# A change to a kernel

A Trainium2 kernel in raw Bass. Each change is traced through the code before it is run; then its result is given, and at the end why.

## The inputs

From the reference program:

~~~python
kernel_name = 'mk_decoder_preln_d1_seqx_r4_3bfc90'
~~~

The reference program's inputs, by name, type and shape:

~~~text
x: float32 [8, 256, 256]
ctx_1024: float32 [8, 256, 256]
L0_attn_in_proj_w: float32 [1160, 256]
L0_attn_conv_w: float32 [640, 4]
L0_attn_conv_b: float32 [640]
L0_attn_dt_bias: float32 [8]
L0_attn_A_log: float32 [8]
L0_attn_D: float32 [8]
L0_attn_ssm_norm_w: float32 [512]
L0_attn_out_proj_w: float32 [256, 512]
L0_attn_rms_w: float32 [256]
L0_attn_fc1_w: float32 [2048, 256]
L0_attn_fc2_w: float32 [256, 1024]
L0_xattn_igate_w: float32 [4, 768]
L0_xattn_igate_b: float32 [4]
L0_xattn_fgate_w: float32 [4, 768]
L0_xattn_fgate_b: float32 [4]
L0_xattn_out_w: float32 [256]
L0_ffn_w_gate: float32 [704, 256]
L0_ffn_w_up: float32 [704, 256]
L0_ffn_w_down: float32 [256, 704]
~~~

## The kernel

This version passes the check below. Parts that the changes do not touch are left out, as marked.

~~~python
from contextlib import ExitStack
import concourse.bass as bass
from concourse import mybir
F32 = mybir.dt.float32
I32 = mybir.dt.int32
BF16 = mybir.dt.bfloat16
ALU = mybir.AluOpType
ACT = mybir.ActivationFunctionType
AX = mybir.AxisListType
P = 128
B, S, D = 8, 256, 256
C = S // P
T = B * C
KD = D // P
DI = 2 * D
NH, HD, NS = 8, 64, 64
CONV = 4
NCH = (DI + 2 * NS) // P
DIN = 2 * DI + 2 * NS + NH
HM = 4 * D
KM = HM // P
# ... lines 22 to 27 stand in the diff
SHRINK = 1.0 - 2.0 ** -22
MASKED = -1e30
LEAD = 4
COUNTS = {
    "project": ("x_in0 x_in1 ln_stats ln_mv ln_ve ln_rstd u_ready u_saved u_read uT_ps uT_ready uT_used xbc_ps "
        "xpad_ready conv_step conv_ready silu_ready xsT_ps xs_saved z_ps z_saved dt_ps dt_saved g_ps g_saved"),
# ... lines 34 to 43 stand in the diff
}
class Shared:
    pass
def row(buf, i):
    return buf[:, bass.ds(i, 1), :].rearrange("p o c -> p (o c)")
def inner(ap, n):
    return ap.unsqueeze(len(ap.shape)).to_broadcast([*ap.shape, n])
def middle(ap, n):
    return ap.unsqueeze(1).to_broadcast([ap.shape[0], n, ap.shape[1]])
def carry(eng, m):
    eng.sem_inc(m.carried, 1)
def pipeline(eng, units, stages):
    depth = max(lag for _, lag in stages)
    loops = (units - depth) // 2
    def peeled(s):
        for stage, lag in stages:
            if 0 <= s - lag < units:
                stage(s - lag, (s - lag) % 2)
    for s in range(depth):
        peeled(s)
    if loops:
        with eng.Fori(0, loops) as j:
            for q in range(2):
                for stage, lag in stages:
                    stage(2 * j + (depth + q - lag), (depth + q - lag) % 2)
    for s in range(depth + 2 * loops, units + depth):
        peeled(s)
def build(nc, a, out, stop=None):
    ctx = ExitStack()
    with ctx:
        scope = [ctx]
        def sb(name, shape, dt=F32):
            return scope[-1].enter_context(nc.sbuf_tensor(name, shape, dt))
        def plain(names):
            return {n: ctx.enter_context(nc.semaphore(n)) for n in names.split()}
# ... lines 79 to 82 left out
        ps = ctx.enter_context(nc.psum_tensor("ps", [P, 8, 512], F32))
        bank = [ps[:, k, :] for k in range(8)]
        m = Shared()
        m.nc, m.a, m.out, m.sb, m.plain, m.bank, m.ps = nc, a, out, sb, plain, bank, ps
        m.to_raise = []
        m.counts = {phase: counting(names) for phase, names in COUNTS.items()}
# ... lines 89 to 100 left out
        m.gate_kv = sb("gate_kv", [P, KD, 2 * XH])
        m.gate_b = sb("gate_b", [P, 2 * XH])
        m.out_w = sb("out_w", [P, D])
        m.ident = sb("ident", [P, P])
        m.le = sb("le", [P, P])
        m.gt = sb("gt", [P, P])
        m.causal = sb("causal", [P, 3, P])
        m.ident_h = sb("ident_h", [P, P], BF16)
# ... lines 109 to 115 stand in the diff
                scope.append(inner_scope)
                for fn in fns:
                    if isinstance(fn, tuple):
                        phase(*fn)
                    else:
                        fn(m)
                scope.pop()
        def allot_mamba(m):
            m.zs = sb("zs", [P, T, DI])
            m.xs = sb("xs", [P, T, DI])
            m.scores = sb("scores", [P, B, 3 * P])
            m.dt_raw = sb("dt_raw", [P, T, NH])
            m.dt = sb("dt", [P, T, NH])
            m.da = sb("da", [P, T, NH])
            m.decay_to_end = sb("decay_to_end", [P, T, NH])
            m.decay_from_start = sb("decay_from_start", [P, T, NH])
        def allot_mlstm(m):
# ... lines 133 to 153 stand in the diff
    with nc.Block() as block:
        @block.sync
        def _(sp):
            sp.dma_start(m.out.rearrange("t p d -> p t d"), m.x_res[:]).then_inc(s["dumped"], 16)
            sp.wait_ge(s["dumped"], 16)
def dump_u(m):
    nc = m.nc
    s = m.plain("dumped added")
    with nc.Block() as block:
        @block.vector
        def _(dve):
            dve.tensor_tensor(m.x_res[:], m.x_res[:], m.u_res[:], ALU.add).then_inc(s["added"], 1)
        @block.sync
        def _(sp):
            sp.wait_ge(s["added"], 1)
            sp.dma_start(m.out.rearrange("t p d -> p t d"), m.x_res[:]).then_inc(s["dumped"], 16)
            sp.wait_ge(s["dumped"], 16)
def load(m):
# ... lines 172 to 177 left out
    with nc.Block() as block:
        @block.tensor
        def _(pe):
            for count in m.to_raise:
                pe.sem_inc(count, LEAD)
        @block.sync
        def _(sp):
            for dst, name in WEIGHTS:
                sp.dma_start(dst[:], a[name]).then_inc(s["weights_in"], 16)
        @block.gpsimd
        def _(pool):
# ... lines 189 to 196 left out
            pool.memset(m.minus_one[:], -1.0).then_inc(s["filled"], 1)
# ... lines 198 to 213 left out
        def _(dve):
            dve.wait_ge(s["weights_in"], 16 * len(WEIGHTS))
            for k in range(DI // P):
                dve.tensor_scalar(m.w_out[:, k, :], m.w_out[:, k, :], m.norm_w[:, k:k + 1], None, ALU.mult)
            for k in range(KD):
                dve.tensor_scalar(m.w_fc1[:, k, :], m.w_fc1[:, k, :], m.rms_w[:, k:k + 1], None, ALU.mult)
            dve.tensor_tensor(m.gate_kv[:], m.gate_w[:, KD:2 * KD, :], m.gate_w[:, 2 * KD:, :], ALU.add)
def project(m):
    nc, sb, bank = m.nc, m.sb, m.bank
# ... lines 223 to 238 left out
    with nc.Block() as block:
        @block.sync
        def _(sp):
            src = m.a["x"].rearrange("(t p) d -> p t d", p=P)
            with sp.Fori(0, B // 2) as j:
                for p in range(2):
                    sp.wait_ge(x_in[p], LEAD + 16 * j)
                    tiles = bass.ds((2 * j + p) * C, C)
                    sp.dma_start(m.x_res[:, tiles, :], src[:, tiles, :]).then_inc(x_in[p], 16)
        @block.vector
        def _(dve):
# ... lines 250 to 268 left out
            def convolve(b, p):
                for k, ch in enumerate(ORDER):
# ... lines 271 to 275 left out
                    for t in range(1, CONV):
                        dve.wait_ge(s["conv_step"], LEAD + (CONV - 1) * n + t)
                        ins = dve.scalar_tensor_tensor(conv[:, r, :], xpad[:, r, t:t + S], m.conv_w[:, ch, t:t + 1],
                                                       conv[:, r, :], ALU.mult, ALU.add)
                        ins.then_inc(s["conv_step"] if t < CONV - 1 else s["conv_ready"], 1)
            def scores(b, p):
                dve.wait_ge(s["g_ps"], LEAD + b + 1)
                dve.tensor_tensor(row(m.scores, b), bank[6][:, 0:3 * P],
                                  m.causal[:].rearrange("p k t -> p (k t)"), ALU.mult).then_inc(s["g_saved"], 1)
# ... lines 285 to 291 left out
        def _(pool):
            def rstds(b, p):
                pool.wait_ge(s["ln_mv"], LEAD + b + 1)
                carry(pool, m)
                pool.tensor_scalar(ve[:, p, :], mv[:, p, :, 1], LN_EPS, None, ALU.add).then_inc(s["ln_ve"], 1)
                pool.wait_ge(s["ln_ve"], LEAD + b + 1)
                pool.tensor_tensor(rstd[:, p, :], ve[:, p, :], m.minus_half[:, 0:C], ALU.pow).then_inc(s["ln_rstd"], 1)
            def keep(b, p):
                pool.wait_ge(s["u_ready"], LEAD + b + 1)
                pool.tensor_copy(m.u_res[:, bass.ds(C * b, C), :], u_st[:, p, :, :]).then_inc(s["u_saved"], 1)
            pipeline(pool, B, [(rstds, 0), (keep, 1)])
        @block.tensor
        def _(pe):
# ... lines 305 to 312 left out
            def channels(b, p):
                pe.wait_ge(s["uT_ready"], LEAD + b + 1)
                for k, ch in enumerate(ORDER):
                    n, r = NCH * b + k, (NCH * p + k) % 2
                    pe.wait_ge(s["xpad_ready"], LEAD + n - 1)
                    w0 = DI + ch * P
# ... lines 319 to 400 left out
    nc, sb, bank = m.nc, m.sb, m.bank
# ... lines 402 to 408 left out
        def _(dve):
            steps = softplus_steps(dve, s["ts_dve"], s["ts_act"], flat(m.dt), flat(m.dt_raw), work, 1.0)
            dve.wait_ge(s["ts_act"], 2)
            dve.tensor_scalar(neg_a[:], neg_a[:], -1.0, None, ALU.mult).then_inc(s["ts_dve"], 1)
            dve.wait_ge(s["ts_dve"], steps + 1)
            dve.tensor_tensor(m.da[:], m.dt[:], middle(neg_a[:], T), ALU.mult).then_inc(s["ts_dve"], 1)
            m.da_at = steps + 2
        @block.tensor
        def _(pe):
            pe.wait_ge(s["ts_dve"], m.da_at)
            pe.matmul(bank[0][:, 0:W], m.gt[:], flat(m.da), start=True, stop=True)
            pe.matmul(bank[1][:, 0:W], m.le[:], flat(m.da), start=True, stop=True).then_inc(s["ts_pe"], 1)
        @block.scalar
        def _(act):
            act.wait_ge(s["ts_dve"], 1)
            act.activation(work[1][:], work[0][:], ACT.Exp, scale=-1.0).then_inc(s["ts_act"], 1)
            act.activation(neg_a[:], m.head_c[:, 1, :], ACT.Exp).then_inc(s["ts_act"], 1)
            act.wait_ge(s["ts_pe"], 1)
            act.activation(flat(m.decay_to_end), bank[0][:, 0:W], ACT.Exp)
            act.activation(flat(m.decay_from_start), bank[1][:, 0:W], ACT.Exp)
def softplus_steps(dve, done, exp_done, out, x, work, sign, before=0):
    absx, e, s2, acc = (w[:] for w in work)
    n = 0
    def step(ins):
        nonlocal n
        n += 1
        ins.then_inc(done, 1)
        dve.wait_ge(done, before + n)
# ... lines 437 to 452 left out
def scan(m):
    nc, sb, bank = m.nc, m.sb, m.bank
# ... lines 455 to 469 left out
    heads = lambda ap: ap.rearrange("p (h c) -> p h c", h=NH)
    with nc.Block() as block:
# ... lines 472 to 503 left out
        def _(pe):
# ... lines 505 to 512 left out
            def turn(b, p, c):
                n = C * b + c
                pe.wait_ge(s["yg_ready"], LEAD + n + 1)
                pe.wait_ge(s["ygT_ready"], LEAD + n)
                for k in range(DI // P):
                    last = pe.transpose(bank[5][:, k * P:(k + 1) * P], yg[:, p, c, k * P:(k + 1) * P], m.ident[:])
                last.then_inc(s["ygT_ps"], 1)
# ... lines 520 to 555 left out
        def _(act):
# ... lines 557 to 563 left out
            def squares(b, p, c):
# ... lines 565 to 571 left out
            def turned(b, c):
# ... lines 573 to 575 left out
                act.activation(ygT[:, c, :], bank[5][:], ACT.Copy).then_inc(s["ygT_ready"], 1)
# ... lines 577 to 592 left out
            def turned_xn(b, p):
                act.wait_ge(s["xnT_ps"], LEAD + b + 1)
                carry(act, m)
                act.activation(row(m.xnT, b), bank[7][:], ACT.Copy).then_inc(s["xnT_ready"], 1)
# ... lines 597 to 601 left out
        def _(dve):
            def inputs(b, p):
# ... lines 604 to 609 left out
                dve.tensor_tensor(heads(edtx[:, p, :]), heads(dtx[:, p, 0, :]),
                                  inner(row(m.decay_to_end, C * b), HD), ALU.mult).then_inc(s["edtx_ready"], 1)
# ... lines 612 to 617 left out
            def outputs(b, p, c):
# ... lines 619 to 624 left out
                if c == 1:
# ... lines 626 to 628 left out
                    dve.tensor_tensor(here, here, other, ALU.add).then_inc(s["y_sum2"], 1)
                    dve.wait_ge(s["y_sum2"], LEAD + b + 1)
                    other = here
                dve.tensor_tensor(here, bank[2 + c][:], other, ALU.add).then_inc(s["y_sum"], 1)
                dve.wait_ge(s["y_sum"], LEAD + n + 1)
                dve.tensor_tensor(yg[:, p, c, :], yg[:, p, c, :], row(m.zs, n), ALU.mult).then_inc(s["yg_ready"], 1)
            def sums(b, p):
# ... lines 636 to 645 left out
class Quantiser:
    def __init__(self, dve, done, name, sb, width, lifted=None):
# ... lines 648 to 653 left out
        self.scale = sb(f"{name}_scale", [P, self.nb])
        self.inv = sb(f"{name}_inv", [P, self.nb])
    STEPS = 9
    STEPS_AWAY = 8
    def step(self, k, unit, x):
# ... lines 659 to 661 left out
        v, g, amax, scale, inv = self.v[:], self.g[:], self.amax[:], self.scale[:], self.inv[:]
# ... lines 663 to 669 left out
        elif k == 1:
            dve.tensor_scalar(scale, amax, 1.0 / 6.0, 1e-12, ALU.mult, ALU.max).then_inc(done, 1)
        elif k == 2:
            dve.reciprocal(inv, scale).then_inc(done, 1)
# ... lines 674 to 679 left out
        elif k == 6:
            if away:
                dve.wait_ge(self.lifted, LEAD + unit + 1)
            dve.scalar_tensor_tensor(v, g, self.lift, v, ALU.add, ALU.add).then_inc(done, 1)
        elif k == 7:
# ... lines 685 to 746 stand in the diff
    gate = sb("gate", [P, 2, 2 * S])
    hid = sb("hid", [P, 2, KM, S])
    st = sb("q_st6", [P, C, 6])
    mv = sb("q_mv", [P, C, 2])
    ve = sb("q_ve", [P, C])
    rstd = sb("q_rstd", [P, C])
    q = sb("q", [P, C, D])
# ... lines 754 to 763 stand in the diff
            pipeline(sp, B, [(load_k, 0)])
        @block.tensor
        def _(pe):
            def fc1(b, pair):
                n, r = PAIRS * b + pair, pair % 2
                pe.wait_ge(s["hid_ready"], LEAD + n - 1)
                for half, base in ((0, 0), (2, HM)):
                    for i in range(2):
                        col = base + (2 * pair + i) * P
                        for kk in range(KD):
                            last = pe.matmul(bank[half + r][:, i * S:(i + 1) * S], m.w_fc1[:, kk, col:col + P],
# ... lines 775 to 780 stand in the diff
                    for k in range(KM):
                        last = pe.matmul(bank[4 + c][:, 0:D], hid[:, p, k, c * P:(c + 1) * P], m.w_fc2[:, k, :],
                                         start=(k == 0), stop=(k == KM - 1))
                    last.then_inc(s["fc2_ps"], 1)
            def turn_q(b, p):
                pe.wait_ge(s["q_ready"], LEAD + b + 1)
                pe.wait_ge(s["qT_kept"], LEAD + b)
                for k in range(KD):
# ... lines 789 to 792 left out
            def gates(b, p):
# ... lines 794 to 796 left out
                for c in range(C):
                    for k in range(KD):
                        pe.matmul(bank[7][:, c * 2 * XH:(c + 1) * 2 * XH], qT[:, k * S + c * P:k * S + (c + 1) * P],
                                  m.gate_w[:, k, :], start=(k == 0), stop=False)
                    for k in range(KD):
                        last = pe.matmul(bank[7][:, c * 2 * XH:(c + 1) * 2 * XH], kT[:, p, k, c * P:(c + 1) * P],
                                         m.gate_kv[:, k, :], start=False, stop=(k == KD - 1))
                last.then_inc(s["gates_ps"], 1)
            pipeline(pe, B, [
                (lambda b, p: fc1(b, 0), 0), (lambda b, p: fc1(b, 1), 0), (turn_q, 2), (lambda b, p: fc1(b, 2), 0),
# ... lines 807 to 812 stand in the diff
                act.wait_ge(s["hid_ready"], LEAD + n - 1)
                act.activation(gate[:, r, :], bank[2 + r][:], ACT.Silu).then_inc(s["gate_ready"], 1)
            def turned_q(b, p):
                act.wait_ge(s["qT_ps"], LEAD + b + 1)
                act.wait_ge(s["gates_ps"], LEAD + b)
                act.activation(qT[:], bank[6][:], ACT.Copy).then_inc(s["qT_ready"], 1)
                act.activation(row(m.xnT, b), bank[6][:], ACT.Copy).then_inc(s["qT_kept"], 1)
            pipeline(act, B, [
                (lambda b, p: silu(b, 0), 0), (lambda b, p: silu(b, 1), 0), (turned_q, 2),
                (lambda b, p: silu(b, 2), 0), (lambda b, p: silu(b, 3), 0)])
        @block.gpsimd
        def _(pool):
            def rstds(b, p):
                pool.wait_ge(s["q_mv_ready"], LEAD + b + 1)
                carry(pool, m)
                pool.tensor_scalar(ve[:], mv[:, :, 1], LN_EPS, None, ALU.add).then_inc(s["q_ve_ready"], 1)
                pool.wait_ge(s["q_ve_ready"], LEAD + b + 1)
                pool.tensor_tensor(rstd[:], ve[:], m.minus_half[:, 0:C], ALU.pow).then_inc(s["q_rstd_ready"], 1)
            def add_mamba(b, p):
                here = bass.ds(C * b, C)
                pool.tensor_tensor(m.x_res[:, here, :], m.x_res[:, here, :], m.u_res[:, here, :], ALU.add)\
                    .then_inc(s["x_u"], 1)
            pipeline(pool, B, [(add_mamba, 0), (rstds, 1)])
        @block.vector
        def _(dve):
            def hidden(b, p, pair):
                n, r = PAIRS * b + pair, pair % 2
                dve.wait_ge(s["gate_ready"], LEAD + n + 1)
                if pair == 0:
                    dve.wait_ge(s["fc2_ps"], LEAD + C * (b - 1))
                dve.tensor_tensor(hid[:, p, 2 * pair:2 * pair + 2, :].rearrange("p k t -> p (k t)"), bank[r][:],
                                  gate[:, r, :], ALU.mult).then_inc(s["hid_ready"], 1)
            def residual(b, p):
                dve.wait_ge(s["x_u"], LEAD + b + 1)
                for c in range(C):
                    n = C * b + c
                    dve.wait_ge(s["fc2_ps"], LEAD + n + 1)
                    dve.tensor_tensor(row(m.x_res, n), row(m.x_res, n), bank[4 + c][:, 0:D], ALU.add)\
                       .then_inc(s["x1_ready"], 1)
                dve.wait_ge(s["x1_ready"], LEAD + C * (b + 1))
# ... lines 853 to 855 left out
                last.then_inc(s["q_stats"], 1)
                dve.wait_ge(s["q_stats"], LEAD + b + 1)
# ... lines 858 to 860 left out
                last.then_inc(s["q_mv_ready"], 1)
            def gate_rows(b, p):
                dve.wait_ge(s["gates_ps"], LEAD + b + 1)
                dve.tensor_tensor(m.graw[:, bass.ds(C * b, C), :],
                                  bank[7][:, 0:C * 2 * XH].rearrange("p (c g) -> p c g", c=C),
                                  middle(m.gate_b[:], C), ALU.add).then_inc(s["gates_saved"], 1)
            def norm(b, p):
                dve.wait_ge(s["q_rstd_ready"], LEAD + b + 1)
                dve.wait_ge(s["qT_ps"], LEAD + b)
                for c in range(C):
# ... lines 871 to 890 stand in the diff
        @block.gpsimd
        def _(pool):
            pool.memset(ones[:], 1.0).then_inc(s["gt_ones"], 1)
        @block.vector
        def _(dve):
            for c in range(C):
                dve.tensor_copy(split(fg)[:, c], by_chunk(XH)[:, c])
                last = dve.tensor_copy(split(ig)[:, c], by_chunk(0)[:, c])
            last.then_inc(s["gt_dve"], 1)
            dve.wait_ge(s["gt_dve"], 1)
            n = 1 + softplus_steps(dve, s["gt_dve"], s["gt_act"], lf[:], fg[:].rearrange("p c r -> p (c r)"), work, -1.0, 1)
            m.lf_at = n
            def step(ins):
                nonlocal n
                n += 1
                ins.then_inc(s["gt_dve"], 1)
                dve.wait_ge(s["gt_dve"], n)
            dve.wait_ge(s["gt_pe"], 1)
            dve.tensor_copy(igT[:], bank[0][0:ROWS, 0:S])
            step(dve.tensor_copy(lfT[:], bank[1][0:ROWS, 0:S]))
            dve.wait_ge(s["gt_ones"], 1)
            step(dve.tensor_tensor_scan(cs[:], ones[:], lfT[:], 0.0, ALU.mult, ALU.add))
# ... lines 913 to 921 stand in the diff
        @block.scalar
# ... lines 923 to 934 stand in the diff
            pe.wait_ge(s["gt_dve"], m.lf_at)
            for c in range(C):
# ... lines 937 to 951 stand in the diff
    w1 = sb("w1", [P, 2, XH, P])
    den = sb("den", [P, 2, C * XH])
    h = sb("h", [P, 2, C * XH, XD])
    sq = sb("sq", [P, C * XH, XD])
    mu = sb("mu", [P, C * XH])
    var = sb("var", [P, 2, C * XH])
    rv = sb("rv", [P, 2, C * XH])
# ... lines 959 to 964 stand in the diff
        @block.sync
        def _(sp):
            def loads(b, p):
                sp.wait_ge(s["qk_ps"], LEAD + C * (b - 1))
# ... lines 969 to 983 stand in the diff
                    last = pe.matmul(bank[par][:].rearrange("p (k t) -> p k t", k=2)[:, :, 0:P], m.ident_h[:],
                                     middle(m.masked_h[:], 2), start=False, stop=True, skip_group_check=True)
                last.then_inc(s["arg0_ps"], 1)
                pe.wait_ge(s["w1_exp"], LEAD + b)
                for par in range(2):
                    pe.matmul(bank[2][:, par * S:(par + 1) * S].rearrange("p (k t) -> p k t", k=2), m.minus_one[:],
                              r[:, par, :, P:S], start=(par == 0), stop=False, skip_group_check=True)
# ... lines 991 to 1019 stand in the diff
                for c, (w, src_ps, done) in enumerate(((w0, s["arg0_ps"], s["w0_exp"]), (w1, s["arg1_ps"], s["w1_exp"]))):
                    act.wait_ge(s["num_ps"], LEAD + b - 1)
                    act.wait_ge(src_ps, LEAD + b + 1)
                    carry(act, m)
                    width = S - c * P
                    for i in range(XH):
                        par, k = i // 2, i % 2
                        src = bank[par][:, k * S:(k + 1) * S] if c == 0 else bank[2][:, i * P:(i + 1) * P]
                        at = c * B * XH + 2 * k + par
                        last = act.activation(w[:, p, i, :], src, ACT.Exp,
                                              bias=m.a_tok[:, bass.ds(b * XH + at, 1)])
                    last.then_inc(done, 1)
            def squares(b, p):
                act.wait_ge(s["c_ready"], LEAD + b + 1)
# ... lines 1034 to 1040 stand in the diff
                n = C * b + c
# ... lines 1042 to 1051 stand in the diff
                sums = ps[:, 6:8, 0:XH * (XD + 1)].rearrange("p c (h e) -> p c h e", e=XD + 1)
                d = both(den[:, p, :])
                dve.wait_ge(s["num_ps"], LEAD + b + 1)
                dve.wait_ge(s["x2_ready"], LEAD + b - 1)
                STEPS = 5
                base = LEAD + STEPS * b
                dve.tensor_scalar(d, sums[:, :, :, XD], -1.0, None, ALU.mult).then_inc(s["post"], 1)
                dve.wait_ge(s["post"], base + 1)
                dve.tensor_tensor(d, sums[:, :, :, XD], d, ALU.max).then_inc(s["post"], 1)
                dve.wait_ge(s["post"], base + 2)
                nm = m.nm_tok[:].rearrange("p (c r) -> p c r", c=C)[:, :, bass.ds(b * XH, XH)]
                dve.scalar_tensor_tensor(d, d, 1e-8, nm, ALU.add, ALU.max).then_inc(s["post"], 1)
                dve.wait_ge(s["post"], base + 3)
                dve.reciprocal(den[:, p, :], den[:, p, :]).then_inc(s["post"], 1)
                dve.wait_ge(s["post"], base + 4)
# ... lines 1067 to 1070 left out
                last.then_inc(s["h_read"], 1)
                dve.wait_ge(s["h_read"], LEAD + b + 1)
                dve.tensor_reduce(mu[:], hp, AX.X, ALU.add).then_inc(s["post"], 1)
                dve.wait_ge(s["post"], base + 5)
                dve.scalar_tensor_tensor(hp, inner(mu[:], XD), -1.0 / XD, hp, ALU.mult, ALU.add).then_inc(s["c_ready"], 1)
            def variance(b, p):
                dve.wait_ge(s["sq_ready"], LEAD + b + 1)
                dve.wait_ge(s["v_rstd"], LEAD + b - 1)
                dve.tensor_reduce(var[:, p, :], sq[:], AX.X, ALU.add).then_inc(s["v_ready"], 1)
            def scale(b, p):
# ... lines 1081 to 1088 stand in the diff
                pool.wait_ge(s["v_ready"], LEAD + b + 1)
                pool.wait_ge(s["hn_ready"], LEAD + b - 1)
                carry(pool, m)
                pool.tensor_scalar(var[:, p, :], var[:, p, :], 1.0 / XD, LN_EPS, ALU.mult, ALU.add).then_inc(s["v_mean"], 1)
                pool.wait_ge(s["v_mean"], LEAD + b + 1)
                pool.tensor_tensor(rv[:, p, :], var[:, p, :], m.minus_half[:, 0:C * XH], ALU.pow).then_inc(s["v_rstd"], 1)
            def residual(b, p):
                pool.wait_ge(s["hn_ready"], LEAD + b + 1)
                rows = h[:, p, :, :].rearrange("p (c h) e -> p c (h e)", c=C)
                pool.tensor_tensor(rows, rows, middle(m.out_w[:], C), ALU.mult).then_inc(s["hn_scaled"], 1)
# ... lines 1099 to 1105 stand in the diff
    st = sb("f_st", [P, 2, 6])
    mv = sb("f_mv", [P, 2, 2])
    ve = sb("f_ve", [P, 2, 1])
    rstd = sb("f_rstd", [P, 2, 1])
    xf = sb("xf", [P, 2, D])
    xT = sb("xT", [P, 2, KD * P])
    sg = sb("sg", [P, FF])
# ... lines 1113 to 1119 left out
    with nc.Block() as block:
        @block.sync
        def _(sp):
            def store(t, p):
                sp.wait_ge(s["y_ready"], LEAD + t + 1)
                sp.dma_start(m.out[bass.ds(t, 1), :, :].rearrange("o p d -> (o p) d"), y[:, p, :])\
                  .then_inc(y_out[p], 16)
            pipeline(sp, T, [(store, 0)])
            for each in y_out:
                sp.wait_ge(each, LEAD + 16 * (T // 2))
        @block.gpsimd
        def _(pool):
            def rstds(t, p):
                pool.wait_ge(s["f_mv_ready"], LEAD + t + 1)
                carry(pool, m)
                pool.tensor_scalar(ve[:, p, :], mv[:, p, 1:2], LN_EPS, None, ALU.add).then_inc(s["f_ve_ready"], 1)
                pool.wait_ge(s["f_ve_ready"], LEAD + t + 1)
                pool.tensor_tensor(rstd[:, p, :], ve[:, p, :], m.minus_half[:, 0:1], ALU.pow).then_inc(s["f_rstd_ready"], 1)
            pipeline(pool, T, [(rstds, 0)])
        @block.tensor
        def _(pe):
            def turn_x(t, p):
                pe.wait_ge(s["xq_step"], LEAD + Quantiser.STEPS_AWAY * (t + 1))
# ... lines 1143 to 1154 left out
            def turn_h(t, p):
                pe.wait_ge(s["hq_step"], LEAD + Quantiser.STEPS_AWAY * (t + 1))
# ... lines 1157 to 1172 left out
        def _(act):
            def turned_h(t, p):
# ... lines 1175 to 1180 left out
                act.activation(flat[0:w, 5 * P:6 * P], bank[6][0:w, P:2 * P], ACT.Copy).then_inc(s["hT_ready"], 1)
# ... lines 1182 to 1186 left out
            def turned_x(t, p):
                act.wait_ge(s["xT_ps"], LEAD + t + 1)
                act.wait_ge(s["gu_ps"], LEAD + t - 1)
                act.activation(xT[:, p, :], bank[0][:, 0:KD * P], ACT.Copy).then_inc(s["xT_ready"], 1)
            def lift_h(t, p):
                act.wait_ge(s["hq_step"], LEAD + Quantiser.STEPS_AWAY * t + 5)
                act.activation(hq.g[:], hq.g[:], ACT.Relu, bias=m.grid_bias[:], scale=GRID).then_inc(s["h_lifted"], 1)
            def lift_x(t, p):
                act.wait_ge(s["xq_step"], LEAD + Quantiser.STEPS_AWAY * t + 5)
                act.activation(xq.g[:], xq.g[:], ACT.Relu, bias=m.grid_bias[:], scale=GRID).then_inc(s["x_lifted"], 1)
            pipeline(act, T, [(turned_h, 4), (lift_h, 3), (lift_x, 1), (silu, 2), (turned_x, 1)])
        @block.vector
        def _(dve):
            def rows(t, p):
                dve.bn_stats(st[:, p, :], row(m.x_res, t)).then_inc(s["f_stats"], 1)
# ... lines 1202 to 1204 left out
            def norm(t, p):
# ... lines 1206 to 1214 left out
            def step_x(k):
                def stage(t, p):
                    if k == 0:
                        dve.wait_ge(s["xf_norm"], LEAD + t + 1)
                        dve.wait_ge(s["xq_step"], LEAD + Quantiser.STEPS_AWAY * t)
                    xq.step(k, t, xf[:, p, :])
                return stage
            def step_h(k):
                def stage(t, p):
                    if k == 0:
                        dve.wait_ge(s["h_prod"], LEAD + t + 1)
                        dve.wait_ge(s["hq_step"], LEAD + Quantiser.STEPS_AWAY * t)
                    hq.step(k, t, hf[:, p, :])
# ... lines 1228 to 1232 left out
            first = [stage for k in range(5) for stage in ((step_h(k), 3), (step_x(k), 1))]
            last = [stage for k in range(6, 9) for stage in ((step_h(k), 3), (step_x(k), 1))]
            pipeline(dve, T, [(product, 3), (norm, 1), *first, (output, 5), (rows, 0), *last])
def kernel(**inputs):
# ... lines 1237 to 1250 left out
    ctx = x["ctx_1024"].reshape(T * P, D)
# ... lines 1252 to 1267 left out
        "ffn_w": np.concatenate([tiles(np.concatenate([x["L0_ffn_w_gate"], x["L0_ffn_w_up"]])).reshape(P, -1),
                                 tiles(x["L0_ffn_w_down"]).reshape(P, -1)], axis=1),
# ... lines 1270 to 1279 left out
~~~

## The check

Each version is built for the chip and then run in the instruction-level simulator with its race detector on. The run must end, and the outputs must be finite and agree with the reference within bounds. A version can fail by a data race, a semaphore race, a deadlock, NaN or inf, wrong values, a read of memory that it has not written, or a refusal by the build. The simulator fills memory that was never written with NaN and refuses most reads of bytes that still belong to an earlier tile.

## Change 1, to the kernel above

~~~diff
--- before.py
+++ after.py
@@ -22,6 +22,8 @@
 XH, XD = 4, 64
 FF = 704
 KF = -(-FF // P)
+GU_ROWS = 2 * FF // P
+FFN_W = GU_ROWS * D + KD * FF
 QB = 16
 LN_EPS = 1e-5
 GRID = 1.5 * 2.0 ** 22
@@ -34,10 +36,9 @@
     "scan": ("ramp_ready seg_ps seg_read decay_ready m_ready dtx_ready edtx_ready g01_ready y_ps dx_ready "
         "off_ready y_sum y_sum2 yg_ready ms_ready ms_mean rs_ready ygT_ps ygT_ready o_ps u2_ready ms2_ready "
         "ms2_mean rs2_ready xn_ready xnT_ps xnT_ready xu_ready"),
-    "quantise": ("wq_step"),
-    "mlp": ("x_u k_in0 k_in1 fc1_ps gate_ready hid_ready fc2_ps x1_ready q_stats q_mv_ready q_ve_ready q_rstd_ready "
+    "mlp": ("wq_step x_u k_in0 k_in1 fc1_ps gate_ready hid_ready fc2_ps x1_ready q_stats q_mv_ready q_ve_ready q_rstd_ready "
         "q_ready qT_ps qT_ready qT_kept gates_ps gates_saved"),
-    "mlstm": ("in0 in1 arg0_ps arg1_ps w0_exp w1_exp qk_ps w_ready num_ps post h_read c_ready sq_ready v_ready "
+    "mlstm": ("half_ps in0 in1 v_in0 v_in1 arg0_ps arg1_ps w0_exp w1_exp qk_ps w_ready num_ps post h_read c_ready sq_ready v_ready "
         "v_mean v_rstd hn_ready hn_scaled x2_ready"),
     "ffn": ("f_stats f_mv_ready f_ve_ready f_rstd_ready xf_norm xq_step xT_ps xT_ready gu_ps sg_ready h_prod "
         "hq_step h_lifted x_lifted hT_ps hT_ready dn_ps y_ready y_out0 y_out1"),
@@ -109,7 +110,7 @@
         m.masked_h = sb("masked_h", [P, P], BF16)
         m.minus_half = sb("minus_half", [P, 16])
         m.grid_bias = sb("grid_bias", [P, 1])
-        m.minus_one = sb("minus_one", [1, P])
+        m.minus_one = sb("minus_one", [3, P], BF16)
         def phase(*fns):
             inner_scope = ExitStack()
             with inner_scope:
@@ -133,21 +134,22 @@
             m.w_fc2 = sb("w_fc2", [P, KM, D])
             m.w_gu = sb("w_gu", [P, KD, 2 * FF])
             m.w_dn = sb("w_dn", [P, KF, D])
-            m.v_aug = sb("v_aug", [P, T, XH * (XD + 1)])
             m.graw = sb("graw", [P, T, 2 * XH])
             m.a_tok = sb("a_tok", [P, C * B * XH])
             m.nm_tok = sb("nm_tok", [P, C * B * XH])
+        def allot_ffn_w(m):
+            m.ffn_w = sb("ffn_w", [P, FFN_W])
         phase(allot_mamba, (load, project), (time_steps,), (scan,))
         if stop == "scan":
             phase(dump_u)
             return
         if stop == "mlp":
-            phase(allot_mlstm, (quantise,), (mlp,), (dump,))
+            phase(allot_mlstm, (allot_ffn_w, (mlp,), (gates,)), (dump,))
             return
         if stop == "mlstm":
-            phase(allot_mlstm, (quantise,), (mlp,), (gates,), (mlstm,), (dump,))
+            phase(allot_mlstm, (allot_ffn_w, (mlp,), (gates,)), (mlstm,), (dump,))
             return
-        phase(allot_mlstm, (quantise,), (mlp,), (gates,), (mlstm,), (ffn,))
+        phase(allot_mlstm, (allot_ffn_w, (mlp,), (gates,)), (mlstm,), (ffn,))
 def dump(m):
     nc = m.nc
     s = m.plain("dumped")
@@ -685,62 +687,6 @@
             dve.scalar_tensor_tensor(v, g, self.lift, v, ALU.add, ALU.subtract).then_inc(done, 1)
         else:
             dve.scalar_tensor_tensor(blocks(x), blocks(v), -1.0, inner(scale, QB), ALU.mult, ALU.mult).then_inc(done, 1)
-def quantise(m):
-    nc, sb, bank = m.nc, m.sb, m.bank
-    ROWS = 2 * FF // P
-    WIDTH = ROWS * D + KD * FF
-    UNIT = FF
-    raw = sb("ffn_w", [P, WIDTH])
-    s = m.counts["quantise"]
-    t = m.plain("raw_in fc2_in v_in ones_set w_turned w_saved")
-    groups = []
-    for kk in range(KD):
-        for j in range(0, ROWS, 4):
-            js = range(j, min(j + 4, ROWS))
-            groups.append(([raw[:, jj * D + kk * P:jj * D + (kk + 1) * P] for jj in js],
-                           m.w_gu[:, kk, j * P:(j + len(js)) * P]))
-    for kk in range(KF):
-        w = min(P, FF - kk * P)
-        at = ROWS * D + kk * P
-        groups.append(([raw[:, at + i * FF:at + i * FF + w] for i in range(KD)], m.w_dn[0:w, kk, :]))
-    with nc.Block() as block:
-        @block.sync
-        def _(sp):
-            sp.dma_start(raw[:], m.a["ffn_w"]).then_inc(t["raw_in"], 16)
-            sp.dma_start(m.w_fc2[:], m.a["w_fc2"]).then_inc(t["fc2_in"], 16)
-            sp.wait_ge(t["fc2_in"], 16)
-            sp.wait_ge(t["v_in"], 16 * T)
-        @block.gpsimd
-        def _(pool):
-            heads = m.v_aug[:].rearrange("p t (h e) -> p t h e", h=XH)
-            pool.memset(m.v_aug[:], 1.0).then_inc(t["ones_set"], 1)
-            pool.wait_ge(t["ones_set"], 1)
-            with pool.Fori(0, T) as i:
-                pool.dma_start(heads[:, bass.ds(i, 1), :, 0:XD].rearrange("p o h e -> p (o h) e"),
-                               m.a["ctx"][bass.ds(i * P, P), :].rearrange("p (h e) -> p h e", h=XH)).then_inc(t["v_in"], 16)
-        @block.vector
-        def _(dve):
-            quantiser = Quantiser(dve, s["wq_step"], "wq", sb, UNIT)
-            dve.wait_ge(t["raw_in"], 16)
-            with dve.Fori(0, WIDTH // UNIT) as i:
-                dve.wait_ge(s["wq_step"], LEAD + Quantiser.STEPS * i)
-                for k in range(9):
-                    quantiser.step(k, i, raw[:, bass.ds(i * UNIT, UNIT)])
-            dve.tensor_scalar(m.out_w[:], m.out_w[:], 1.0, None, ALU.add)
-        @block.tensor
-        def _(pe):
-            pe.wait_ge(s["wq_step"], LEAD + Quantiser.STEPS * (WIDTH // UNIT))
-            for n, (sources, _) in enumerate(groups):
-                if n >= 4:
-                    pe.wait_ge(t["w_saved"], n - 3)
-                for k, src in enumerate(sources):
-                    last = pe.transpose(bank[n % 4][0:src.shape[1], k * P:(k + 1) * P], src, m.ident[:])
-                last.then_inc(t["w_turned"], 1)
-        @block.scalar
-        def _(act):
-            for n, (sources, dst) in enumerate(groups):
-                act.wait_ge(t["w_turned"], n + 1)
-                act.activation(dst, bank[n % 4][0:dst.shape[0], 0:dst.shape[1]], ACT.Copy).then_inc(t["w_saved"], 1)
 def mlp(m):
     nc, sb, bank = m.nc, m.sb, m.bank
     PAIRS = KM // 2
@@ -754,10 +700,14 @@
     qT = sb("qT", [P, KD * S])
     kT = sb("kT", [P, 2, KD, S])
     s = m.counts["mlp"]
+    t = m.plain("ffn_w_in fc2_in")
+    UNIT = FFN_W // B
+    wq = Quantiser(nc.vector, s["wq_step"], "wq", sb, UNIT)
     k_in = (s["k_in0"], s["k_in1"])
     with nc.Block() as block:
         @block.sync
         def _(sp):
+            sp.dma_start(m.w_fc2[:], m.a["w_fc2"]).then_inc(t["fc2_in"], 16)
             def load_k(b, p):
                 sp.wait_ge(s["gates_ps"], LEAD + b - 1)
                 sp.dma_start(kT[:, p, :, :], m.a["ctxT"][:, :, bass.ds(b * S, S)]).then_inc(k_in[p], 16)
@@ -775,6 +725,7 @@
                                              row(m.xnT, b)[:, kk * S:(kk + 1) * S], start=(kk == 0), stop=(kk == KD - 1))
                 last.then_inc(s["fc1_ps"], 1)
             def fc2(b, p):
+                pe.wait_ge(t["fc2_in"], 16)
                 pe.wait_ge(s["hid_ready"], LEAD + PAIRS * (b + 1))
                 pe.wait_ge(s["x1_ready"], LEAD + C * b)
                 for c in range(C):
@@ -807,6 +758,7 @@
                 (lambda b, p: fc1(b, 3), 0), (fc2, 1), (gates, 2)])
         @block.scalar
         def _(act):
+            act.dma_start(m.ffn_w[:], m.a["ffn_w"]).then_inc(t["ffn_w_in"], 16)
             def silu(b, pair):
                 n, r = PAIRS * b + pair, pair % 2
                 act.wait_ge(s["fc1_ps"], LEAD + n + 1)
@@ -871,20 +823,43 @@
                     last = dve.tensor_scalar(q[:, c, :], row(m.x_res, C * b + c), mv[:, c, 0:1], rstd[:, c:c + 1],
                                              ALU.subtract, ALU.mult)
                 last.then_inc(s["q_ready"], 1)
+            def weights(first, end):
+                def stage(b, p):
+                    if first == 0:
+                        dve.wait_ge(t["ffn_w_in"], 16)
+                        dve.wait_ge(s["wq_step"], LEAD + Quantiser.STEPS * b)
+                    for k in range(first, end):
+                        wq.step(k, b, m.ffn_w[:, bass.ds(b * UNIT, UNIT)])
+                return stage
+            def pair(k):
+                return lambda b, p: hidden(b, p, k)
             pipeline(dve, B, [
-                *((lambda b, p, k=k: hidden(b, p, k), 0) for k in range(PAIRS)), (residual, 1), (gate_rows, 2),
-                (norm, 1)])
+                (pair(0), 0), (weights(0, 3), 1), (pair(1), 0), (weights(3, 5), 1), (pair(2), 0), (weights(5, 7), 1),
+                (pair(3), 0), (weights(7, 9), 1), (residual, 1), (gate_rows, 2), (norm, 1)])
 def gates(m):
     nc, sb, bank = m.nc, m.sb, m.bank
     ROWS = B * XH
-    m.rows_dram = nc.dram_tensor("running_max", (ROWS, S), F32).ap()
+    m.rows_dram = nc.dram_tensor("running_max", (ROWS, 3, S), BF16).ap()
+    parts = sb("max_parts", [ROWS, 3, S], BF16)
+    rest = sb("max_rest", [ROWS, 2, S])
     ig = sb("ig", [P, C, ROWS])
     fg = sb("fg", [P, C, ROWS])
     lf = sb("lf", [P, C * ROWS])
     work = [sb(f"lsp{k}", [P, C * ROWS]) for k in range(4)]
     igT, lfT, cs, aT, R, nm = (sb(n, [ROWS, S]) for n in ("igT", "lfT", "cs", "aT", "R", "nm"))
     ones = sb("ones", [ROWS, S])
-    s = m.plain("gt_dve gt_act gt_pe gt_ones gt_row")
+    s = m.plain("gt_dve gt_act gt_pe gt_ones gt_row w_turned w_saved")
+    groups = []
+    for kk in range(KD):
+        for j in range(0, GU_ROWS, 4):
+            js = range(j, min(j + 4, GU_ROWS))
+            groups.append(([m.ffn_w[:, jj * D + kk * P:jj * D + (kk + 1) * P] for jj in js],
+                           m.w_gu[:, kk, j * P:(j + len(js)) * P]))
+    for kk in range(KF):
+        w = min(P, FF - kk * P)
+        at = GU_ROWS * D + kk * P
+        groups.append(([m.ffn_w[:, at + i * FF:at + i * FF + w] for i in range(KD)], m.w_dn[0:w, kk, :]))
+    BETWEEN = 6
     by_chunk = lambda lo: m.graw[:, :, lo:lo + XH].rearrange("p (b c) h -> p c b h", c=C)
     split = lambda t: t[:].rearrange("p c (b h) -> p c b h", h=XH)
     with nc.Block() as block:
@@ -913,9 +888,15 @@
             step(dve.scalar_tensor_tensor(aT[:], cs[:], -1.0, lfT[:], ALU.mult, ALU.add))
             step(dve.tensor_tensor(aT[:], aT[:], igT[:], ALU.add))
             step(dve.tensor_tensor_scan(R[:], aT[:], aT[:], -3e38, ALU.max, ALU.max))
-            m.r_at = n
             step(dve.tensor_tensor(nm[:], cs[:], R[:], ALU.add))
             m.nm_at = n
+            step(dve.tensor_copy(parts[:, 0, :], R[:]))
+            step(dve.tensor_tensor(rest[:, 0, :], R[:], parts[:, 0, :], ALU.subtract))
+            step(dve.tensor_copy(parts[:, 1, :], rest[:, 0, :]))
+            step(dve.tensor_tensor(rest[:, 1, :], rest[:, 0, :], parts[:, 1, :], ALU.subtract))
+            step(dve.tensor_copy(parts[:, 2, :], rest[:, 1, :]))
+            m.parts_at = n
+            dve.tensor_scalar(m.out_w[:], m.out_w[:], 1.0, None, ALU.add)
             dve.wait_ge(s["gt_pe"], 2)
             dve.tensor_copy(m.a_tok[:], bank[2][:, 0:C * ROWS])
             dve.tensor_scalar(m.nm_tok[:], bank[3][:, 0:C * ROWS], 1e-8, None, ALU.add)
@@ -923,12 +904,20 @@
         def _(act):
             act.wait_ge(s["gt_dve"], 2)
             act.activation(work[1][:], work[0][:], ACT.Exp, scale=-1.0).then_inc(s["gt_act"], 1)
+            def save(n):
+                dst = groups[n][1]
+                act.wait_ge(s["w_turned"], n + 1)
+                act.activation(dst, bank[4 + n % 4][0:dst.shape[0], 0:dst.shape[1]], ACT.Copy).then_inc(s["w_saved"], 1)
+            for n in range(BETWEEN):
+                save(n)
             act.wait_ge(s["gt_dve"], m.nm_at)
             act.activation(nm[:], nm[:], ACT.Exp, scale=-1.0).then_inc(s["gt_act"], 1)
+            for n in range(BETWEEN, len(groups)):
+                save(n)
         @block.sync
         def _(sp):
-            sp.wait_ge(s["gt_dve"], m.r_at)
-            sp.dma_start(m.rows_dram, R[:]).then_inc(s["gt_row"], 16)
+            sp.wait_ge(s["gt_dve"], m.parts_at)
+            sp.dma_start(m.rows_dram, parts[:]).then_inc(s["gt_row"], 16)
             sp.wait_ge(s["gt_row"], 16)
         @block.tensor
         def _(pe):
@@ -937,15 +926,26 @@
                 pe.transpose(bank[0][0:ROWS, c * P:(c + 1) * P], ig[:, c, :], m.ident[:])
                 last = pe.transpose(bank[1][0:ROWS, c * P:(c + 1) * P], lf[:, c * ROWS:(c + 1) * ROWS], m.ident[:])
             last.then_inc(s["gt_pe"], 1)
+            def turn(n):
+                if n >= 4:
+                    pe.wait_ge(s["w_saved"], n - 3)
+                for k, src in enumerate(groups[n][0]):
+                    last = pe.transpose(bank[4 + n % 4][0:src.shape[1], k * P:(k + 1) * P], src, m.ident[:])
+                last.then_inc(s["w_turned"], 1)
+            for n in range(BETWEEN):
+                turn(n)
             pe.wait_ge(s["gt_act"], 2)
             for c in range(C):
                 pe.transpose(bank[2][:, c * ROWS:(c + 1) * ROWS], aT[:, c * P:(c + 1) * P], m.ident[0:ROWS, 0:ROWS])
                 last = pe.transpose(bank[3][:, c * ROWS:(c + 1) * ROWS], nm[:, c * P:(c + 1) * P],
                                     m.ident[0:ROWS, 0:ROWS])
             last.then_inc(s["gt_pe"], 1)
+            for n in range(BETWEEN, len(groups)):
+                turn(n)
 def mlstm(m):
     nc, sb, bank, ps = m.nc, m.sb, m.bank, m.ps
-    rmax = sb("rmax", [1, 2, XH * S])
+    rmax = sb("rmax", [3, 2, XH * S], BF16)
+    v = sb("v", [P, 2, C, XH * (XD + 1)])
     kT = sb("kT2", [P, 2, KD, S])
     qT = sb("qT2", [P, 2, KD, S])
     w0 = sb("w0", [P, 2, XH, S])
@@ -959,6 +959,8 @@
     s = m.counts["mlstm"]
     arrived = (s["in0"], s["in1"])
     LOADS = 3
+    v_in = (s["v_in0"], s["v_in1"])
+    t = m.plain("ones_set")
     def both(ap):
         return ap.rearrange("p (c h) -> p c h", c=C)
     with nc.Block() as block:
@@ -969,15 +971,23 @@
                 carry(sp, m)
                 sp.dma_start(kT[:, p, :, :], m.a["ctxT"][:, :, bass.ds(b * S, S)]).then_inc(arrived[p], 16)
                 sp.dma_start(qT[:, p, :, :].rearrange("p k t -> p (k t)"), row(m.xnT, b)).then_inc(arrived[p], 16)
-                sp.dma_start(rmax[0:1, p, :].rearrange("o (h t) -> o h t", h=XH),
-                             m.rows_dram[bass.ds(b * XH, XH), :].unsqueeze(0)).then_inc(arrived[p], 16)
-            pipeline(sp, B, [(loads, 0)])
+                sp.dma_start(rmax[:, p, :].rearrange("j (h t) -> j h t", h=XH),
+                             m.rows_dram[bass.ds(b * XH, XH), :, :].rearrange("h j t -> j h t")).then_inc(arrived[p], 16)
+            def load_v(b, p):
+                sp.wait_ge(s["num_ps"], LEAD + b - 1)
+                carry(sp, m)
+                for c in range(C):
+                    sp.dma_start(v[:, p, c, :].rearrange("p (h e) -> p h e", h=XH)[:, :, 0:XD],
+                                 m.a["ctx"][bass.ds((C * b + c) * P, P), :].rearrange("p (h e) -> p h e", h=XH))\
+                      .then_inc(v_in[p], 16)
+            sp.wait_ge(t["ones_set"], 1)
+            pipeline(sp, B, [(loads, 0), (load_v, 1)])
         @block.tensor
         def _(pe):
             def args(b, p):
                 pe.wait_ge(arrived[p], LEAD + 8 * LOADS * b + LOADS * (16 - 8 * p))
                 pe.wait_ge(s["w0_exp"], LEAD + b)
-                r = rmax[0:1, p, :].rearrange("o (k par t) -> o par k t", par=2, k=2)
+                r = rmax[:, p, :].rearrange("j (k par t) -> j par k t", par=2, k=2)
                 for par in range(2):
                     pe.matmul(bank[par][:].rearrange("p (k t) -> p k t", k=2), m.minus_one[:], r[:, par], start=True,
                               stop=False, skip_group_check=True)
@@ -991,29 +1001,32 @@
                 pe.matmul(bank[2][:].rearrange("p (h t) -> p h t", h=XH), m.ident_h[:], middle(m.masked_h[:], XH),
                           start=False, stop=True, skip_group_check=True).then_inc(s["arg1_ps"], 1)
             def scores(b, p, c):
-                n = C * b + c
-                pe.wait_ge(s["w_ready"], LEAD + n)
+                pe.wait_ge(s["w_ready"], LEAD + C * (b - 1) + c + 1)
                 width = S - c * P
                 for par in range(2):
                     lanes = slice(XD * par, XD * par + XD)
+                    if c == 1 and par == 1:
+                        last.then_inc(s["half_ps"], 1)
+                        pe.wait_ge(s["half_ps"], LEAD + b + 1)
                     for k in range(KD):
-                        last = pe.matmul(bank[3 + par][:, k * width:(k + 1) * width],
+                        to = bank[3 + par] if c == 0 else bank[5][:, par * S:]
+                        last = pe.matmul(to[:, k * width:(k + 1) * width],
                                          kT[lanes, p, k, c * P:(c + 1) * P], qT[lanes, p, k, c * P:S],
                                          start=True, stop=True)
                 last.then_inc(s["qk_ps"], 1)
             def sums(b, p):
                 pe.wait_ge(s["w_ready"], LEAD + C * (b + 1))
                 pe.wait_ge(s["h_read"], LEAD + b)
+                pe.wait_ge(v_in[p], LEAD + C * (8 * b + (16 - 8 * p)))
                 for hd in range(XH):
                     i = 2 * (hd % 2) + hd // 2
                     cols = slice(hd * (XD + 1), (hd + 1) * (XD + 1))
-                    pe.matmul(bank[6][:, cols], w0[:, p, i, 0:P], row(m.v_aug, C * b)[:, cols], start=True, stop=True)
-                    pe.matmul(bank[7][:, cols], w0[:, p, i, P:S], row(m.v_aug, C * b)[:, cols], start=True, stop=False)
-                    last = pe.matmul(bank[7][:, cols], w1[:, p, i, :], row(m.v_aug, C * b + 1)[:, cols], start=False,
+                    pe.matmul(bank[6][:, cols], w0[:, p, i, 0:P], v[:, p, 0, cols], start=True, stop=True)
+                    pe.matmul(bank[7][:, cols], w0[:, p, i, P:S], v[:, p, 0, cols], start=True, stop=False)
+                    last = pe.matmul(bank[7][:, cols], w1[:, p, i, :], v[:, p, 1, cols], start=False,
                                      stop=True)
                 last.then_inc(s["num_ps"], 1)
-            pipeline(pe, B, [(args, 0), (lambda b, p: scores(b, p, 0), 0), (sums, 1),
-                             (lambda b, p: scores(b, p, 1), 0)])
+            pipeline(pe, B, [(lambda b, p: scores(b, p, 0), 1), (lambda b, p: scores(b, p, 1), 1), (sums, 2), (args, 0)])
         @block.scalar
         def _(act):
             def exps(b, p):
@@ -1034,7 +1047,7 @@
                 act.wait_ge(s["v_ready"], LEAD + b)
                 act.activation(sq[:].rearrange("p g e -> p (g e)"), h[:, p, :, :].rearrange("p g e -> p (g e)"),
                                ACT.Square).then_inc(s["sq_ready"], 1)
-            pipeline(act, B, [(exps, 0), (squares, 1)])
+            pipeline(act, B, [(exps, 0), (squares, 2)])
         @block.vector
         def _(dve):
             def weights(b, p, c):
@@ -1042,10 +1055,9 @@
                 w, done = ((w0, s["w0_exp"]), (w1, s["w1_exp"]))[c]
                 dve.wait_ge(s["qk_ps"], LEAD + n + 1)
                 dve.wait_ge(done, LEAD + b + 1)
-                width = S - c * P
-                for par in range(2):
-                    mine = w[:, p, 2 * par:2 * par + 2, :].rearrange("p k t -> p (k t)")
-                    last = dve.scalar_tensor_tensor(mine, bank[3 + par][:, 0:2 * width], XD ** -0.5, mine, ALU.mult,
+                for k in range(2 if c == 0 else 1):
+                    mine = (w[:, p, 2 * k:2 * k + 2, :] if c == 0 else w[:, p, :, :]).rearrange("p k t -> p (k t)")
+                    last = dve.scalar_tensor_tensor(mine, bank[3 + k if c == 0 else 5][:], XD ** -0.5, mine, ALU.mult,
                                                     ALU.mult)
                 last.then_inc(s["w_ready"], 1)
             def normalise(b, p):
@@ -1081,8 +1093,8 @@
                 dve.wait_ge(s["v_rstd"], LEAD + b + 1)
                 hp = h[:, p, :, :]
                 dve.tensor_tensor(hp, hp, inner(rv[:, p, :], XD), ALU.mult).then_inc(s["hn_ready"], 1)
-            pipeline(dve, B, [(lambda b, p: weights(b, p, 0), 0), (lambda b, p: weights(b, p, 1), 0),
-                              (normalise, 1), (variance, 1), (scale, 2)])
+            pipeline(dve, B, [(lambda b, p: weights(b, p, 0), 1), (variance, 3), (lambda b, p: weights(b, p, 1), 1),
+                              (normalise, 2), (scale, 3)])
         @block.gpsimd
         def _(pool):
             def rstds(b, p):
@@ -1099,7 +1111,8 @@
                 pool.wait_ge(s["hn_scaled"], LEAD + b + 1)
                 here = m.x_res[:, bass.ds(C * b, C), :]
                 pool.tensor_tensor(here, here, rows, ALU.add).then_inc(s["x2_ready"], 1)
-            pipeline(pool, B, [(rstds, 1), (residual, 2)])
+            pool.memset(v[:], 1.0).then_inc(t["ones_set"], 1)
+            pipeline(pool, B, [(rstds, 3), (residual, 3)])
 def ffn(m):
     nc, sb, bank, ps = m.nc, m.sb, m.bank, m.ps
     HALF = FF // 2
~~~

### Trace

1. The diff in order.
   - Constants GU_ROWS and FFN_W.
   - COUNTS: wq_step moves to mlp; half_ps, v_in0 and v_in1 are new.
   - minus_one becomes [3, P] BF16.
   - v_aug goes; ffn_w gets a scope over mlp and gates.
   - quantise is deleted.
   - mlp: loads of w_fc2 (SP) and ffn_w (ACT), a PE wait in fc2, quantiser stages on DVE.
   - gates: a three-part bf16 split of R, weight transposes in banks 4-7, out_w + 1.
   - mlstm: three-row rmax, double-buffered v, loads by SP, scores for c=1 in bank 5 with half_ps, and shifted lags.

2. Sizes. GU_ROWS = 1408/128 = 11 and FFN_W = 11*256 + 2*704 = 4224. UNIT = 4224/8 = 528 = 33 blocks of 16, and 8*528 = 4224 exactly. Row boundaries at multiples of 256 and 704 are multiples of 16, so no block changes its members. v_aug frees 16640 B and ffn_w holds 16896 B beside the mlp buffers. The visible mlp buffers reach roughly 155 KB, far from the limit.

3. What went with quantise? The fc2_in wait returns as `pe.wait_ge(t["fc2_in"], 16)` ahead of the w_fc2 reads. raw_in becomes `dve.wait_ge(t["ffn_w_in"], 16)` in the first==0 stage, ahead of every ffn_w access. The ones memset and v loads reappear in mlstm, and out_w + 1 in gates, one block before its reader. Nothing is orphaned.

4. Quantiser interleaving. Unit b runs k=0-2, 3-4, 5-6, 7-8 between hidden stages, which is 9 increments. Unit 0 ends at LEAD+9, and unit 1 waits for LEAD+9*1. The per-step waits lie in left-out lines, but wq has a single user and the step order k=0..8 is kept. The stages need no other engine after the DMA, so they close no cycle. Can it be built on nc.vector outside the block? ffn's ACT block uses hq.g ahead of the vector block, so objects of this class are already made outside a vector function.

5. gates transposes. Groups: 2*3 + 6 = 12. Group 2 has 3 rows and fills columns 1024:1408; group 11 has w=64. turn(4) waits w_saved >= 1, so bank 4 was read; turn(11) waits 8, so group 7 has left bank 7. Could PE and ACT deadlock? PE turns 0-5, then waits gt_act 2. ACT saves 0-5, then waits nm_at. DVE reaches nm_at with gt_pe 1, raised before turn(0). No cycle. Banks 0-3 stay with the old users.

6. The R split. Each step() waits for its own increment, so every bf16 part is visible to the subtraction after it. Three 8-bit parts cover fp32's 24 bits. SP waits parts_at before its DMA, and waits gt_row inside the block. rows_dram is [32, 3, S]; the load reads [4, 3, S] as j h t into [3, 4, 256], matching shapes. Contraction over K=3 with -1 gives -R. All three rows of minus_one are covered by `pool.memset(m.minus_one[:], -1.0)`. Both operands are bf16 and the result is fp32 in PSUM, legal for TensorE.

7. Scores layout. c=0: bank 3+par, k at k*256; weights multiplies w0[2k:2k+2] with bank 3+k, where exps uses i = 2*par+k. Matches. c=1: bank 5 at par*256 + k*128 is i*128, matching w1 flattened to 512.

8. Bank 5 is written from lanes 0-63 and 64-127. The Trainium skill's PSUM page says different row tiles may not write one bank at the same time. The code puts half_ps on the last par=0 matmul and waits LEAD+b+1 before par=1; PE matmuls complete in order, so both par=0 writes have finished. For the next b, par=0 waits w_ready >= LEAD+2b, meaning weights(b-1,1) has read the bank. Its qk_ps wait covered the par=1 writes. For c=0 the wait LEAD+2(b-1)+1 covers weights(b-1,0), freeing banks 3 and 4. Closed.

9. v. DMA b=0 takes v_in0 to LEAD+32, and sums(0) waits LEAD+2*16. b=1: 2*(8+8)=32 on v_in1. b=2: 2*(16+16)=64. b=7: 2*(56+8)=128, four trips of 32. Overwrite: load_v(2) waits num_ps >= LEAD+1, after sums(0). The ones column comes from the memset; SP waits ones_set before any DMA, and PE is behind v_in. Both DMAs share a semaphore, but only the full total is waited for, and the next pair is issued after PE has passed it.

10. kT, qT, rmax. loads(b) waits LEAD+2(b-1), so scores(b-2) is complete; args(b-2) was issued earlier on PE. args(b) waits all three loads (48, 48, 96, ...) one step before scores(b). Safe despite the lag.

11. Pipeline for cycles. PE step s: scores(s-1), sums(s-2), args(s). DVE: weights0(s-1), variance(s-3), weights1(s-1), normalise(s-2), scale(s-3). ACT: exps(s), squares(s-2). Pool: rstds(s-3), residual(s-3).
    - s=2: scores(1) need weights(0) of DVE step 1. sums(0) needs those too. exps(2) needs num_ps LEAD+1 from sums(0), then args(2). normalise(0) needs sums(0), squares(0) needs normalise(0).
    - s=3: weights0(2) needs exps(2), ready; variance(0) needs squares(0), ready; normalise(1) needs sums(1), and sums(1) needs h_read from normalise(0). scale(0) needs pool's rstds(0), which needs variance(0).
    - s=10: normalise is finished; variance(7) and scale(7) run. DVE depth 3 gives 2 loop trips, units 3-6 at parity (3+q-lag)%2, correct for 2j offsets.

12. Single buffers. sq: squares(b) waits v_ready LEAD+b, variance(b-1), which precedes normalise(b) on DVE; no cycle and no overwrite. mu: variance(b) waits sq_ready before normalise(b+1) rewrites mu, so the last mu read is ordered. h[p]: normalise(b) waits x2_ready LEAD+b-1, residual(b-2), fed by scale(b-2) one DVE step earlier. var and rv waits v_rstd and hn_ready still cover b-2.

13. Semaphore supply: three new counts and one fewer plain semaphore, a net two. No name repeats, since quantise's are gone.

14. No failure follows from the printed lines. The riskiest new access is the par=1 write into bank 5, closed by `pe.wait_ge(s["half_ps"], LEAD + b + 1)`. Residual doubt lies in left-out Quantiser lines and builder checks. The forecast is a pass.

Verdict before the run: it passes the check (chance of passing: 84 in 100).

### Result

The version passed the check.

## Why change 1 passed

A near version failed with a data race:

~~~text
PsumBankConflict: PSUM bank conflict (core 0): PE WRITE(ps) and the earlier PE WRITE(ps) both use PSUM bank 5, partitions 0-31, and nothing orders them: the earlier instruction is PE instruction #1121 and engine PE is only synchronized with PE instructions through #1108. PSUM collision: two Tensor Engine matmuls from different row tiles (stationary operands at SBUF partitions 0 and 64, tiling mode 64x128) write the same PSUM bank quadrant (partitions 0-127 and 0-127) without ordering. The PE array runs different row tiles of one tiling mode concurrently; on trn2 this is NRT error 1004 (PSUM_COLLISION) at 4 or more fp32 columns per matmul and silently wrong sums at 1-2 columns.
[cut]
~~~

From that version to this one:

~~~diff
--- before.py
+++ after.py
@@ -39,5 +39,5 @@
     "mlp": ("wq_step x_u k_in0 k_in1 fc1_ps gate_ready hid_ready fc2_ps x1_ready q_stats q_mv_ready q_ve_ready q_rstd_ready "
         "q_ready qT_ps qT_ready qT_kept gates_ps gates_saved"),
-    "mlstm": ("in0 in1 v_in0 v_in1 arg0_ps arg1_ps w0_exp w1_exp qk_ps w_ready num_ps post h_read c_ready sq_ready v_ready "
+    "mlstm": ("half_ps in0 in1 v_in0 v_in1 arg0_ps arg1_ps w0_exp w1_exp qk_ps w_ready num_ps post h_read c_ready sq_ready v_ready "
         "v_mean v_rstd hn_ready hn_scaled x2_ready"),
     "ffn": ("f_stats f_mv_ready f_ve_ready f_rstd_ready xf_norm xq_step xT_ps xT_ready gu_ps sg_ready h_prod "
@@ -1006,4 +1006,7 @@
                 for par in range(2):
                     lanes = slice(XD * par, XD * par + XD)
+                    if c == 1 and par == 1:
+                        last.then_inc(s["half_ps"], 1)
+                        pe.wait_ge(s["half_ps"], LEAD + b + 1)
                     for k in range(KD):
                         to = bank[3 + par] if c == 0 else bank[5][:, par * S:]
~~~

The easiest place to break is the new home of the c=1 scores. The c=0 scores put each `par` in its own bank, `bank[3 + par]`, as the old kernel did for both chunks. For c=1 both halves now go to `bank[5][:, par * S:]`, while `lanes = slice(XD * par, XD * par + XD)` starts the operands at partition 0, then 64. These are two row tiles writing one bank.

The deciding rule is in the Trainium skill's PSUM page and in the message: TensorE writes from different row tiles of one tiling mode may not share a bank × quadrant at the same time, even at disjoint columns. Queue order does not settle it.

The near version lacks exactly `last.then_inc(s["half_ps"], 1)` and `pe.wait_ge(s["half_ps"], LEAD + b + 1)`. Its message reports two PE writes to bank 5, stationary operands at partitions 0 and 64, tiling mode 64x128, with the earlier write, #1121, beyond the synchronised #1108. In mlstm only the c=1 scores matmuls write bank 5, with par=0 operands at partition 0 and par=1 operands at 64, so the pair is one of each.

In this version the increment rides on the last par=0 matmul, and PE waits for it before par=1. In the other direction, par=0 of the next b waits w_ready at LEAD + 2b. That follows `weights(b-1, 1)`, which waited on qk_ps from the last par=1 matmul.

The trace in hindsight. The forecast was right. Step 8 decided it: it named the two row tiles in bank 5, cited the rule and closed both directions with the half_ps and w_ready waits. Step 11 is false in "2 loop trips, units 3-6": the loop covers steps 3 to 6, which on DVE are units 2-5 at lag 1, 1-4 at lag 2 and 0-3 at lag 3. The parity it gives is right. Step 2's "roughly 155 KB" is a guess, since many allocations are left out. Step 4 leaned on left-out Quantiser lines. The pass settles the space, Quantiser and builder doubts for this build and simulator; no run on a chip is shown.

To carry over. When matmuls of one tiling mode whose operands start at different partitions are moved from separate PSUM banks into one bank quadrant, check for a completion wait or an explicit drain between the row tiles in both directions, the next iteration included; disjoint columns and PE queue order do not replace it.
